# A change to a kernel

A Trainium2 kernel in Tile for eight cores. Each change is traced through the code before it is run; then its result is given, and at the end why.

## The inputs

From the reference program:

~~~python
kernel_name = 'mk_macaron_d2_jaxref_r8_ed6a13'
~~~

The reference program's inputs, by name, type and shape, before any split over the cores:

~~~text
L0_attn_x: bfloat16 [4, 256, 256]
L0_attn_Wq: bfloat16 [2048, 256]
L0_attn_Wk: bfloat16 [512, 256]
L0_attn_Wv: bfloat16 [512, 256]
L0_attn_Wo: bfloat16 [256, 2048]
L0_ffn_w_gate_up: bfloat16 [2048, 256]
L0_ffn_w_down: bfloat16 [256, 1024]
L1_attn_W_qkv: bfloat16 [768, 256]
L1_attn_W_o: bfloat16 [256, 256]
L1_ffn_gate_w: bfloat16 [8, 256]
L1_ffn_w_gate: bfloat16 [8, 256, 176]
L1_ffn_w_up: bfloat16 [8, 256, 176]
L1_ffn_w_down: bfloat16 [8, 176, 256]
L1_ffn_sw_gate: bfloat16 [256, 704]
L1_ffn_sw_up: bfloat16 [256, 704]
L1_ffn_sw_down: bfloat16 [704, 256]
L1_ffn_shared_gate_w: bfloat16 [256, 1]
~~~

## The kernel

This version passes the check below.

~~~python
import numpy as np
import ml_dtypes
from concourse import bass, mybir
from concourse.libnrt import PhysicalAddress
from concourse.replica_groups import get_dma_mask_from_physical, logical_to_physical_core_id
F32 = mybir.dt.float32
BF = mybir.dt.bfloat16
FH = mybir.dt.float16
FR = mybir.dt.float32r
ALU = mybir.AluOpType
ACT = mybir.ActivationFunctionType
AX = mybir.AxisListType
NEG = -1.0e30
TOK = ("core_a", "core_b")
def input_shard_spec():
    return {
        "L0_attn_x": (TOK, "hbm", None),
        "L0_ffn_w_down": (None, "hbm"),
        "L0_attn_Wq": ("hbm", None),
        "L0_attn_Wk": ("hbm", None),
        "L0_attn_Wv": ("hbm", None),
        "L0_attn_Wo": (None, "hbm"),
        "L1_attn_W_o": (None, "hbm"),
    }
def _tables():
    inv0 = 1.0 / 10000.0 ** (np.arange(0, 128, 2, dtype=np.float32) / 128)
    inv1 = 1.0 / 10000.0 ** (np.arange(0, 16, 2, dtype=np.float32) / 16)
    ident = np.eye(128, dtype=np.float32)
    perm0 = np.zeros((128, 128), np.float32)
    for m in range(128):
        if m < 64:
            perm0[m + 64, m] = -1.0
        else:
            perm0[m - 64, m] = 1.0
    perm1 = np.zeros((128, 128), np.float32)
    for m in range(128):
        if m % 2 == 0:
            perm1[m + 1, m] = -1.0
        else:
            perm1[m - 1, m] = 1.0
    rowm = np.zeros((128, 8), np.float32)
    for p in range(128):
        rowm[p, p // 16] = 1.0
    i = np.arange(128)[:, None]
    j = np.arange(128)[None, :]
    tri = np.where(j <= i, 0.0, NEG).astype(np.float32)
    zero = np.zeros((128, 128), np.float32)
    halves = []
    tabs = []
    for half in range(2):
        pos = np.arange(128, dtype=np.float32) + 128 * half
        f0 = np.repeat(inv0, 2)[:, None] * pos[None, :]
        f1 = np.tile(np.repeat(inv1, 2), 8)[:, None] * pos[None, :]
        m0 = tri if half == 0 else zero
        m1 = np.full((128, 128), NEG, np.float32) if half == 0 else zero
        halves.append(np.concatenate(
            [m0, tri, m1], axis=1))
        sp0 = np.roll(np.sin(f0), 64, axis=0)
        tabs.append(np.concatenate([np.cos(f0), sp0, np.cos(f1), np.sin(f1)], axis=1))
    masks = np.concatenate(halves).astype(ml_dtypes.bfloat16)
    tabs = np.concatenate(tabs).astype(np.float32)
    stat = np.concatenate([ident, perm1], axis=1).astype(np.float16)
    statf = np.concatenate([ident, perm0, np.ones((128, 128), np.float32)], axis=1).astype(np.float32)
    return masks, tabs, stat, statf, rowm, ident.astype(ml_dtypes.bfloat16)
def _peer(arm, r):
    lg = arm.logical - arm.logical % 8 + r
    ph = logical_to_physical_core_id(lg, 0, trn_type="TRN2")
    return PhysicalAddress.from_phys(ph), get_dma_mask_from_physical(arm.pa.phys, ph)
def kernel(tc, ins, outs):
    nc = tc.nc
    out = outs[0]
    POOL = mybir.EngineType.Pool
    mask_np, tab_np, stat_np, statf_np, rowm_np, identb_np = _tables()
    identb_d = nc.inline_tensor(identb_np, name="identb_tab")
    mask_d = nc.inline_tensor(mask_np, name="mask_tab")
    tab_d = nc.inline_tensor(tab_np, name="rope_tab")
    statf_d = nc.inline_tensor(statf_np, name="statf_tab")
    stat_d = nc.inline_tensor(stat_np, name="stat_tab")
    rowm_d = nc.inline_tensor(rowm_np, name="rowm_tab")
    with (
        tc.manual_schedule(engines={POOL, mybir.EngineType.SP}),
        tc.tile_pool(name="const", bufs=1) as cp,
        tc.tile_pool(name="wts", bufs=1) as wp,
        tc.tile_pool(name="work", bufs=2) as sp,
        tc.tile_pool(name="small", bufs=4) as mp,
        tc.tile_pool(name="ps", bufs=1, space=bass.MemoryType.PSUM) as pp,
    ):
        def psA(name="A"):
            return pp.tile([128, 512], F32, name=name, tag="A", bufs=4)
        def psB(name="B", dt=F32):
            return pp.tile([128, 512 if dt == F32 else 1024], dt, name=name, tag="B", bufs=3)
        def psC(name="C"):
            return pp.tile([128, 512], F32, name=name, tag="C", bufs=1)
        stat = cp.tile([128, 256], FH, name="stat")
        statf = cp.tile([128, 384], F32, name="statf")
        permr = cp.tile([128, 256], FR, name="permr")
        identb = cp.tile([128, 128], BF, name="identb")
        xin = cp.tile([128, 256], BF, name="xin")
        masks = cp.tile([128, 3 * 128], BF, name="masks")
        tabs = cp.tile([128, 4 * 128], F32, name="tabs")
        rowm = cp.tile([128, 8], F32, name="rowm")
        nGU = wp.tile([128, 8, 256], BF, name="nGU")
        nD = wp.tile([128, 2, 512], BF, name="nD")
        nQ = wp.tile([128, 8, 256], BF, name="nQ")
        nK = wp.tile([128, 2, 256], BF, name="nK")
        nV = wp.tile([128, 2, 256], BF, name="nV")
        nO = wp.tile([128, 2, 1024], BF, name="nO")
        nQKV1 = wp.tile([128, 3, 256], BF, name="nQKV1")
        nO1 = wp.tile([128, 2, 128], BF, name="nO1")
        nGW = wp.tile([8, 256], BF, name="nGW")
        ha = nc.scalar.partition_id() % 2
        nc.sync.dma_start(out=identb[:], in_=identb_d[:, :])
        nc.sync.dma_start(out=xin[:], in_=ins["L0_attn_x"][0])
        gu = ins["L0_ffn_w_gate_up"]
        half = nc.sync.partition_id() % 2
        nc.scalar.dma_start(out=nGU[:, 0:4], in_=gu[bass.ds(ha * 512, 512), :].rearrange("(b p) h -> p b h", p=128))
        nc.sync.dma_start(out=nGU[:, 4:8],
                          in_=gu[bass.ds(half * 512 + 1024, 512), :].rearrange("(b p) h -> p b h", p=128))
        nc.sync.dma_start(out=stat[:], in_=stat_d[:, :])
        nc.sync.dma_start(out=nD[:], in_=ins["L0_ffn_w_down"].rearrange("(b p) i -> p b i", p=128))
        nc.sync.dma_start(out=nK[:], in_=ins["L0_attn_Wk"].rearrange("(b p) h -> p b h", p=128))
        nc.sync.dma_start(out=nV[:], in_=ins["L0_attn_Wv"].rearrange("(b p) h -> p b h", p=128))
        nc.sync.dma_start(out=nQ[:], in_=ins["L0_attn_Wq"].rearrange("(b p) h -> p b h", p=128))
        def touch(dst, src):
            nc.vector.tensor_copy(dst, src)
        def load2():
            nc.sync.dma_start(out=statf[:], in_=statf_d[:, :])
            nc.sync.dma_start(out=tabs[:], in_=tab_d[bass.ds(half * 128, 128), :])
            nc.sync.dma_start(out=masks[:], in_=mask_d[bass.ds(half * 128, 128), :])
        def load2b():
            nc.sync.dma_start(out=nO[:], in_=ins["L0_attn_Wo"].rearrange("(b p) i -> p b i", p=128))
            for i in range(3):
                nc.sync.dma_start(out=nQKV1[:, i, :], in_=ins["L1_attn_W_qkv"][bass.ds(half * 128 + i * 256, 128), :])
            nc.sync.dma_start(out=nO1[:], in_=ins["L1_attn_W_o"].rearrange("(b p) h -> p b h", p=128))
            nc.sync.dma_start(out=nGW[:], in_=ins["L1_ffn_gate_w"][:, :])
            nc.sync.dma_start(out=rowm[:], in_=rowm_d[:, :])
            for k in range(2):
                nc.sync.dma_start(out=sgw[:, k, :], in_=ins["L1_ffn_shared_gate_w"][k * 128:(k + 1) * 128, :])
        wG = wp.tile([128, 2, 2112], BF, name="wG")
        wU = wp.tile([128, 2, 2112], BF, name="wU")
        wD = wp.tile([128, 17, 256], BF, name="wD")
        wR = wp.tile([128, 2, 9], BF, name="wR")
        sgw = wp.tile([128, 2, 1], BF, name="sgw")
        def load3(t, rn, sn):
            for k in range(2):
                nc.sync.dma_start(
                    out=t[:, k, 0:1408].rearrange("p (e i) -> p e i", e=8),
                    in_=ins[rn][:, k * 128:(k + 1) * 128, :].rearrange("e p i -> p e i"))
                nc.sync.dma_start(out=t[:, k, 1408:2112], in_=ins[sn][k * 128:(k + 1) * 128, :])
        def load4():
            nc.sync.dma_start(out=wD[:, 0:11, :],
                              in_=ins["L1_ffn_w_down"].rearrange("e i h -> (e i) h").rearrange("(c p) h -> p c h", p=128))
            sd = ins["L1_ffn_sw_down"]
            nc.sync.dma_start(out=wD[:, 11:16, :], in_=sd[0:640, :].rearrange("(c p) h -> p c h", p=128))
            nc.sync.dma_start(out=wD[0:64, 16, :], in_=sd[640:704, :])
        ident = stat[:, 0:128]
        rot0 = (permr[:, 0:128], permr[:, 128:256])
        rot1 = (ident, stat[:, 128:256])
        identf = statf[:, 0:128]
        ones = statf[:, 256:384]
        tab0 = tabs[:, 0:256].rearrange("p (a t) -> p a t", a=2)
        tab1 = tabs[:, 256:512].rearrange("p (a t) -> p a t", a=2)
        mask0 = masks[:, 0:128]
        mask1 = masks[:, 128:384]
        epsm = cp.tile([128, 1], F32, name="epsm")
        nc.gpsimd.memset(epsm[:], -0.5)
        m1 = wp.tile([128, 3072], BF, name="m1")
        m2 = wp.tile([128, 3072], BF, name="m2")
        m3 = wp.tile([128, 3072], BF, name="m3")
        o1 = wp.tile([128, 3072], BF, name="o1")
        o2 = wp.tile([128, 3072], BF, name="o2")
        o3 = wp.tile([128, 3072], BF, name="o3")
        W1, W2, W3 = (m1, o1), (m2, o2), (m3, o3)
        k0o = wp.tile([128, 512], FR, name="k0o")
        v0o = wp.tile([128, 512], FH, name="v0o")
        kv1 = wp.tile([128, 528], FH, name="kv1")
        kv1o = wp.tile([128, 528], FH, name="kv1o")
        fin = wp.tile([128, 8, 256], BF, name="fin")
        nc.vector.memset(fin[:], 0.0)
        nc.gpsimd.memset(kv1[:], 1.0)
        copy_flip = [0]
        def evac(dst, src, eng=None):
            if eng is None:
                copy_flip[0] ^= 1
                eng = copy_flip[0]
            if eng:
                nc.vector.tensor_copy(dst, src)
            else:
                nc.scalar.copy(dst, src)
        def transpose_into(dst, blocks, eng=None):
            ps = psB("tps", BF)
            for i, b in enumerate(blocks):
                nc.tensor.transpose(ps[:, i * 128:(i + 1) * 128], b, identb[:])
            evac(dst, ps[:, 0:len(blocks) * 128], eng)
        def warm(src, n):
            ps = psA("warm")
            for i in range(n):
                nc.tensor.matmul(ps[:], lhsT=ident, rhs=src, start=True, stop=True)
        def preload(fn, after):
            t = mp.tile([128, 1], F32, name="pre")
            nc.scalar.activation(t[:], after, fn)
        with tc.collective(
            replica_groups=[list(range(8))],
            shared_outs=[o1[:], o2[:], o3[:], k0o[:], v0o[:], kv1o[:], fin[:]],
            sems=8,
        ) as cc:
            def to_partner(mine, other, sem):
                for arm in tc.SwitchCoreId([POOL], n=128):
                    me = arm.logical % 8
                    pa, mk = _peer(arm, me ^ 1)
                    cc.remote_dma(other, mine, remote_sem=sem, pid=pa.pnc, routing_id=pa.rid, dma_engine_mask=mk)
                cc.wait_inc(sem, 16, acquire=[other])
            def prep1():
                for hk in range(2):
                    transpose_into(m1[:, hk * 1024:(hk + 1) * 1024],
                                   [nGU[:, b, hk * 128:(hk + 1) * 128] for b in range(8)])
                to_partner(m1[:, 0:2048], o1[:, 0:2048], cc.sems[0])
                transpose_into(m1[:, 2048:3072],
                               [nD[:, b, ic * 128:(ic + 1) * 128] for ic in range(4) for b in range(2)])
                to_partner(m1[:, 2048:3072], o1[:, 2048:3072], cc.sems[7])
                touch(statf[:, 0:1], m1[:, 3071:3072])
                load2()
            def prep2():
                for hk in range(2):
                    transpose_into(m2[:, hk * 1024:(hk + 1) * 1024],
                                   [nQ[:, b, hk * 128:(hk + 1) * 128] for b in range(8)])
                transpose_into(m2[:, 2048:3072],
                               [t[:, b, hk * 128:(hk + 1) * 128] for t in (nK, nV) for hk in range(2) for b in range(2)])
                to_partner(m2[:], o2[:], cc.sems[1])
                touch(nO[:, 0, 0:1], m2[:, 3071:3072])
                load2b()
            def prep3():
                for q in range(2):
                    transpose_into(m3[:, q * 1024:(q + 1) * 1024],
                                   [nO[:, b, hd * 128:(hd + 1) * 128] for hd in range(4 * q, 4 * q + 4) for b in range(2)], 0)
                transpose_into(m3[:, 2048:3072],
                               [nQKV1[:, b, hk * 128:(hk + 1) * 128] for hk in range(2) for b in range(3)]
                               + [nO1[:, b, :] for b in range(2)], 0)
                to_partner(m3[:], o3[:], cc.sems[2])
                touch(wU[:, 0, 0:1], m3[:, 3071:3072])
                load3(wU, "L1_ffn_w_up", "L1_ffn_sw_up")
                load4()
                ps = psB("gwps", BF)
                for k in range(2):
                    nc.tensor.transpose(ps[:, k * 8:(k + 1) * 8], nGW[:, k * 128:(k + 1) * 128], identb[0:8, 0:8])
                for k in range(2):
                    nc.scalar.copy(wR[:, k, 0:8], ps[:, k * 8:(k + 1) * 8])
                    nc.scalar.copy(wR[:, k, 8:9], sgw[:, k, :])
            def stats0(x):
                st = mp.tile([128, 6], F32, name="st")
                mv = mp.tile([128, 2], F32, name="mv")
                nc.vector.bn_stats(st[:], x)
                nc.vector.bn_aggr(mv[:], st[:])
                nm = mp.tile([128, 1], F32, name="nmean")
                nc.vector.tensor_scalar(nm[:], mv[:, 0:1], -1.0, None, ALU.mult)
                ve = mp.tile([128, 1], F32, name="ve")
                nc.gpsimd.tensor_scalar(ve[:], mv[:, 1:2], 1e-5, None, ALU.add)
                r = mp.tile([128, 1], F32, name="r")
                nc.gpsimd.tensor_tensor(r[:], ve[:], epsm[:], ALU.pow)
                return nm, r
            def stats(x, s):
                nm = mp.tile([128, 1], F32, name="nmean")
                nc.vector.tensor_scalar(nm[:], s[:], -1.0 / 256, None, ALU.mult)
                sq = sp.tile([128, 256], F32, name="sq")
                ss = mp.tile([128, 1], F32, name="ss2")
                nc.scalar.activation(sq[:], x, ACT.Square, bias=nm[:], accum_out=ss[:])
                ve = mp.tile([128, 1], F32, name="ve")
                nc.gpsimd.tensor_scalar(ve[:], ss[:], 1.0 / 256, 1e-5, ALU.mult, ALU.add)
                r = mp.tile([128, 1], F32, name="r")
                nc.gpsimd.tensor_tensor(r[:], ve[:], epsm[:], ALU.pow)
                return nm, r
            def residual(ps, c, x):
                xn = sp.tile([128, 256], F32, name="xres", bufs=3)
                s = mp.tile([128, 1], F32, name="xsum")
                nc.vector.scalar_tensor_tensor(xn[:], ps, c, x, ALU.mult, ALU.add, accum_out=s[:])
                return xn, s
            def transposed(xb, lo=None):
                ps = psB("xps", FH)
                srcs = [xb] if lo is None else [xb, lo]
                for i, t in enumerate(srcs):
                    for k in range(2):
                        nc.tensor.transpose(ps[:, (2 * i + k) * 128:(2 * i + k + 1) * 128],
                                            t[:, k * 128:(k + 1) * 128], ident)
                n = 2 * len(srcs)
                xT = sp.tile([128, n, 128], FH, name="xT%d" % n)
                nc.vector.tensor_copy(xT[:].rearrange("p k t -> p (k t)"), ps[:, 0:n * 128])
                return xT
            def centred(x, nm, split=False):
                xb = sp.tile([128, 256], FH, name="xb")
                nc.vector.tensor_scalar(xb[:], x, nm[:], None, ALU.add)
                if not split:
                    return xb, None
                xl = sp.tile([128, 256], FH, name="xl")
                nc.vector.scalar_tensor_tensor(xl[:], x, nm[:], xb[:], ALU.add, ALU.subtract)
                return xb, xl
            def ffn_head(x, nm, r):
                xb, _ = centred(x, nm)
                D = sp.tile([128, 128], FH, name="Dx")
                nc.vector.tensor_scalar(D[:], ident, r[:], None, ALU.mult)
                px = psB("xps")
                for k in range(2):
                    nc.tensor.matmul(px[:, k * 128:(k + 1) * 128], lhsT=xb[:, k * 128:(k + 1) * 128], rhs=D[:],
                                     start=True, stop=True)
                xT = sp.tile([128, 2, 128], FH, name="xTf")
                nc.vector.tensor_copy(xT[:].rearrange("p k t -> p (k t)"), px[:, 0:256])
                return xT
            def ffn(x, xT, exp_next, mid=None):
                ps_o = psC("ffo")
                hT = sp.tile([128, 8, 128], FH, name="hT")
                for q in range(2):
                    if q == 1 and mid is not None:
                        mid()
                    w = W1[q]
                    ps = [psA("ffg"), psA("ffu")]
                    for u in range(2):
                        for c in range(4):
                            for k in range(2):
                                o = k * 1024 + u * 512 + c * 128
                                nc.tensor.matmul(ps[u][:, c * 128:(c + 1) * 128], lhsT=w[:, o:o + 128],
                                                 rhs=xT[:, k, :], start=(k == 0), stop=(k == 1))
                    sg = sp.tile([128, 512], FH, name="sg")
                    nc.scalar.activation(sg[:], ps[0][:], ACT.Silu)
                    nc.vector.tensor_tensor(hT[:, 4 * q:4 * q + 4, :].rearrange("p c t -> p (c t)"),
                                            ps[1][:], sg[:], ALU.mult)
                if exp_next:
                    preload(ACT.Exp, sg[:, 0:1])
                for ic in range(8):
                    nc.tensor.matmul(ps_o[:, 0:256], lhsT=hT[:, ic, :],
                                     rhs=W1[ic // 4][:, 2048 + (ic % 4) * 256:2048 + (ic % 4 + 1) * 256],
                                     start=(ic == 0), stop=(ic == 7))
                warm(hT[:, 4:8, :].rearrange("p c t -> p (c t)"), 6)
                return residual(ps_o[:, 0:256], 0.5, x)
            def rope_tables(r, tab):
                D = sp.tile([128, 128], F32, name="Dr")
                nc.vector.tensor_scalar(D[:], identf, r[:], None, ALU.mult)
                ps = psB("rb")
                nc.tensor.matmul(ps[:, 0:128], lhsT=ones, rhs=D[:], start=True, stop=True)
                cs = sp.tile([128, 2, 128], F32, name="cs")
                nc.vector.tensor_tensor(cs[:], tab, ps[:, 0:128].unsqueeze(1).to_broadcast([128, 2, 128]), ALU.mult)
                return cs
            def rope(dst, ps, cs, rot, scale, n, dt):
                t = sp.tile([128, 2, n, 128], dt, name="rt%d" % n)
                p3 = ps.rearrange("p (n t) -> p n t", n=n)
                for a in range(2):
                    nc.vector.tensor_tensor(t[:, a], p3, cs[:, a, :].unsqueeze(1).to_broadcast([128, n, 128]), ALU.mult)
                pr = psB("rot")
                for a in range(2):
                    nc.tensor.matmul(pr[:, 0:n * 128], lhsT=rot[a], rhs=t[:, a].rearrange("p n t -> p (n t)"),
                                     start=(a == 0), stop=(a == 1))
                nc.scalar.activation(dst, pr[:, 0:n * 128], ACT.Copy, scale=scale)
            def attn0(x, nm, r):
                nc.scalar.copy(permr[:], statf[:, 0:256])
                xT = transposed(*centred(x, nm, True))
                cs = rope_tables(r, tab0)
                kT = sp.tile([128, 512], FR, name="k0", bufs=1)
                vv = sp.tile([128, 512], FH, name="v0", bufs=1)
                ps = psA("k0")
                for g in range(4):
                    for k in range(4):
                        o = 2048 + (k % 2) * 256 + (g % 2) * 128
                        nc.tensor.matmul(ps[:, g * 128:(g + 1) * 128], lhsT=W2[g // 2][:, o:o + 128], rhs=xT[:, k, :],
                                         start=(k == 0), stop=(k == 3))
                rope(kT[:], ps[:], cs, rot0, 1.0, 4, FR)
                to_partner(kT[:], k0o[:], cc.sems[3])
                ps = psA("v0")
                for s in range(2):
                    for k in range(2):
                        o = 2560 + k * 256
                        nc.tensor.matmul(ps[:, s * 256:(s + 1) * 256], lhsT=xT[:, k, :],
                                         rhs=W2[s][:, o:o + 256], start=(k == 0), stop=(k == 1))
                nc.scalar.activation(vv[:], ps[:], ACT.Copy, scale=r[:])
                to_partner(vv[:], v0o[:], cc.sems[6])
                touch(wG[:, 0, 0:2], vv[:, 0:2])
                touch(wG[:, 0, 0:2], kT[:, 0:2])
                load3(wG, "L1_ffn_w_gate", "L1_ffn_sw_gate")
                qT = [sp.tile([128, 4, 128], FR, name="qT%d" % i, bufs=1) for i in range(4)]
                def project(c4):
                    pq = psA("q0")
                    for c in range(4):
                        h = 4 * c4 + c
                        for k in range(4):
                            o = (k % 2) * 1024 + (h % 8) * 128
                            nc.tensor.matmul(pq[:, c * 128:(c + 1) * 128], lhsT=W2[h // 8][:, o:o + 128],
                                             rhs=xT[:, k, :], start=(k == 0), stop=(k == 3))
                    rope(qT[c4][:].rearrange("p c t -> p (c t)"), pq[:], cs, rot0, float(128 ** -0.5), 4, FR)
                ps_o = psC("ao")
                def unit(u):
                    g = u // 2
                    go = (g + 2) % 4
                    S = psA("S")
                    s4 = S[:].rearrange("p (h b k) -> p h b k", h=2, b=2)
                    for hh in range(2):
                        h = 2 * u + hh
                        q = qT[h // 4][:, h % 4, :]
                        o = hh * 256
                        nc.tensor.matmul(S[:, o:o + 128], lhsT=q, rhs=kT[:, g * 128:(g + 1) * 128],
                                         start=True, stop=True)
                        nc.tensor.matmul(S[:, o + 128:o + 256], lhsT=q, rhs=k0o[:, go * 128:(go + 1) * 128],
                                         start=True, stop=False)
                        nc.tensor.matmul(S[:, o + 128:o + 256], lhsT=ident, rhs=mask0, start=False, stop=True)
                    mx = mp.tile([128, 2], F32, name="mx")
                    ss = mp.tile([128, 2], F32, name="ss")
                    rs = mp.tile([128, 2], F32, name="rs")
                    P = sp.tile([128, 2, 256], FH, name="P0", bufs=3)
                    s3 = S[:].rearrange("p (h k) -> p h k", h=2)
                    nc.vector.tensor_reduce(mx[:], s3, AX.X, ALU.max, negate=True)
                    for hh in range(2):
                        nc.scalar.activation(P[:, hh, :], s3[:, hh, :], ACT.Exp, bias=mx[:, hh:hh + 1],
                                             accum_out=ss[:, hh:hh + 1])
                    nc.vector.reciprocal(rs[:], ss[:])
                    Dh = sp.tile([128, 2, 128], FH, name="Dh", bufs=3)
                    for hh in range(2):
                        nc.vector.tensor_scalar(Dh[:, hh, :], ident, rs[:, hh:hh + 1], None, ALU.mult)
                    pt = psB("pt")
                    for kb in range(2):
                        for hh in range(2):
                            nc.tensor.matmul(pt[:, kb * 256 + hh * 128:kb * 256 + (hh + 1) * 128],
                                             lhsT=P[:, hh, kb * 128:(kb + 1) * 128], rhs=Dh[:, hh, :],
                                             start=True, stop=True)
                    PT = sp.tile([128, 512], FH, name="PT0", bufs=3)
                    evac(PT[:], pt[:], u == 6)
                    ot = psB("ot")
                    nc.tensor.matmul(ot[:, 0:256], lhsT=vv[:, g * 128:(g + 1) * 128], rhs=PT[:, 0:256],
                                     start=True, stop=False)
                    nc.tensor.matmul(ot[:, 0:256], lhsT=v0o[:, go * 128:(go + 1) * 128], rhs=PT[:, 256:512],
                                     start=False, stop=True)
                    aT = sp.tile([128, 2, 128], FH, name="aT", bufs=3)
                    evac(aT[:].rearrange("p c t -> p (c t)"), ot[:, 0:256], 1)
                    for hh in range(2):
                        h = 2 * u + hh
                        nc.tensor.matmul(ps_o[:, 0:256], lhsT=aT[:, hh, :],
                                         rhs=W3[h // 8][:, (h % 8) * 256:(h % 8 + 1) * 256],
                                         start=(h == 0), stop=(h == 15))
                    if u > 4:
                        warm(P[:].rearrange("p h k -> p (h k)"), 3)
                    return PT, aT
                project(0)
                project(1)
                prep3()
                unit(0)
                unit(1)
                project(2)
                unit(2)
                unit(3)
                project(3)
                for u in range(4, 8):
                    PT, aT = unit(u)
                preload(ACT.Silu, aT[:, 1, 0:1])
                warm(PT[:], 6)
                return residual(ps_o[:, 0:256], 1.0, x)
            def attn1(x, nm, r):
                xT = transposed(centred(x, nm)[0])
                cs = rope_tables(r, tab1)
                kT, v1 = kv1[:, 0:256], kv1[:, 256:528].rearrange("p (h d) -> p h d", d=17)
                def proj(b):
                    ps = psA("qk1")
                    for c in range(2):
                        for k in range(2):
                            o = 2048 + k * 384 + b * 128
                            nc.tensor.matmul(ps[:, c * 128:(c + 1) * 128], lhsT=W3[c][:, o:o + 128], rhs=xT[:, k, :],
                                             start=(k == 0), stop=(k == 1))
                    return ps
                ps = proj(1)
                rope(kT, ps[:, 0:256], cs, rot1, 1.0, 2, FH)
                ps = psA("v1")
                for c in range(2):
                    for k in range(2):
                        o = 2048 + k * 384 + 256
                        nc.tensor.matmul(ps[:, c * 128:(c + 1) * 128], lhsT=xT[:, k, :], rhs=W3[c][:, o:o + 128],
                                         start=(k == 0), stop=(k == 1))
                nc.scalar.activation(v1[:, :, 0:16], ps[:, 0:256].rearrange("p (h d) -> p h d", d=16), ACT.Copy, scale=r[:])
                to_partner(kv1[:], kv1o[:], cc.sems[4])
                ps = proj(0)
                qT = sp.tile([128, 256], FH, name="q1T", bufs=1)
                rope(qT[:], ps[:, 0:256], cs, rot1, 0.25, 2, FH)
                qm = sp.tile([128, 8, 256], FH, name="qm", bufs=1)
                for j in range(8):
                    nc.vector.tensor_scalar(qm[:, j, :], qT[:], rowm[:, j:j + 1], None, ALU.mult)
                py = psC("y1")
                p17 = py[:, 0:272].rearrange("p (h d) -> p h d", d=17)
                pt = PT = None
                for u in range(8):
                    S = psA("S")
                    s3 = S[:].rearrange("p (h k) -> p h k", h=2)
                    for hh in range(2):
                        h = 2 * u + hh
                        c, j = h // 8, h % 8
                        o = hh * 256
                        for t, off, cc_ in ((kv1, 0, c), (kv1o, 128, 1 - c)):
                            nc.tensor.matmul(S[:, o + off:o + off + 128], lhsT=qm[:, j, c * 128:(c + 1) * 128],
                                             rhs=t[:, cc_ * 128:(cc_ + 1) * 128], start=True, stop=False)
                            nc.tensor.matmul(S[:, o + off:o + off + 128], lhsT=ident,
                                             rhs=mask1[:, off:off + 128], start=False, stop=True)
                    mx = mp.tile([128, 2], F32, name="mx")
                    P = sp.tile([128, 2, 256], FH, name="P1", bufs=3)
                    nc.vector.tensor_reduce(mx[:], s3, AX.X, ALU.max, negate=True)
                    for hh in range(2):
                        nc.scalar.activation(P[:, hh, :], s3[:, hh, :], ACT.Exp, bias=mx[:, hh:hh + 1])
                    pt = psB("pt", FH)
                    for hh in range(2):
                        for kb in range(2):
                            i = hh * 2 + kb
                            nc.tensor.transpose(pt[:, i * 128:(i + 1) * 128], P[:, hh, kb * 128:(kb + 1) * 128], ident)
                    PT = sp.tile([128, 4, 128], FH, name="PT1", bufs=3)
                    evac(PT[:].rearrange("p c t -> p (c t)"), pt[:, 0:512], u % 2 or u > 5)
                    for hh in range(2):
                        h = 2 * u + hh
                        for kb, t, ho in ((0, kv1, h), (1, kv1o, (h + 8) % 16)):
                            nc.tensor.matmul(py[:, h * 17:(h + 1) * 17], lhsT=PT[:, hh * 2 + kb, :],
                                             rhs=t[:, 256 + ho * 17:256 + (ho + 1) * 17], start=(kb == 0), stop=(kb == 1))
                preload(ACT.Silu, P[:, 1, 0:1])
                warm(PT[:].rearrange("p c t -> p (c t)"), 12)
                rsa = sp.tile([128, 16], F32, name="rsa", bufs=1)
                nc.vector.reciprocal(rsa[:], p17[:, :, 16])
                yb = sp.tile([128, 256], FH, name="yb")
                nc.vector.tensor_tensor(yb[:].rearrange("p (h d) -> p h d", h=16), p17[:, :, 0:16],
                                        rsa[:].unsqueeze(2).to_broadcast([128, 16, 16]), ALU.mult)
                yT = transposed(yb)
                ps_o = psC("a1o")
                for k in range(2):
                    nc.tensor.matmul(ps_o[:, 0:256], lhsT=yT[:, k, :], rhs=W3[k][:, 2816:3072],
                                     start=(k == 0), stop=(k == 1))
                return residual(ps_o[:, 0:256], 1.0, x)
            def moe(x, nm, r, last):
                xT = transposed(*centred(x, nm, True))
                pr = psB("rt")
                for k in range(4):
                    nc.tensor.matmul(pr[:, 0:9], lhsT=xT[:, k, :], rhs=wR[:, k % 2, :], start=(k == 0), stop=(k == 3))
                L = mp.tile([128, 9], F32, name="L")
                nc.vector.tensor_scalar(L[:], pr[:, 0:9], r[:], None, ALU.mult)
                m8 = mp.tile([128, 8], F32, name="m8")
                nc.vector.max(m8[:], L[:, 0:8])
                nb = mp.tile([128, 1], F32, name="nb")
                nc.vector.tensor_scalar(nb[:], m8[:, 0:1], m8[:, 1:2], -0.5, ALU.add, ALU.mult)
                th = mp.tile([128, 9], F32, name="th")
                nc.scalar.activation(th[:, 0:8], L[:, 0:8], ACT.Tanh, bias=nb[:])
                nc.scalar.activation(th[:, 8:9], L[:, 8:9], ACT.Tanh, scale=0.5)
                qr = mp.tile([128, 1], F32, name="qr")
                nc.vector.tensor_scalar(qr[:], r[:], 0.25, None, ALU.mult)
                cw = mp.tile([128, 9], F32, name="cw")
                nc.vector.tensor_scalar(cw[:], th[:], 1.0, qr[:], ALU.add, ALU.mult)
                nc.vector.scalar_tensor_tensor(cw[:, 0:8], L[:, 0:8], m8[:, 1:2], cw[:, 0:8], ALU.is_ge, ALU.mult)
                h = sp.tile([128, 2112], FH, name="hmoe", bufs=1)
                hT = sp.tile([128, 17, 128], FH, name="hmT", bufs=1)
                ps_o = psC("mo")
                done = [0]
                def down(upto):
                    n0, n1 = done[0], (17 if upto == 2112 else upto // 128)
                    while n0 < n1:
                        n = min(8, n1 - n0)
                        ps = psB("hT", FH)
                        full = 0
                        for i in range(n):
                            c = n0 + i
                            w = 64 if c == 16 else 128
                            nc.tensor.transpose(ps[0:w, i * 128:(i + 1) * 128], h[:, c * 128:c * 128 + w], ident)
                            full += w == 128
                        if full:
                            evac(hT[:, n0:n0 + full, :].rearrange("p c t -> p (c t)"), ps[:, 0:full * 128])
                        if full < n:
                            evac(hT[0:64, 16, :], ps[0:64, full * 128:(full + 1) * 128])
                        for i in range(n):
                            c = n0 + i
                            w = 64 if c == 16 else 128
                            nc.tensor.matmul(ps_o[:, 0:256], lhsT=hT[0:w, c, :], rhs=wD[0:w, c, :],
                                             start=(c == 0), stop=(c == 16))
                        n0 += n
                    done[0] = n0
                for j in range(6):
                    pg, pu = psA("mg"), psA("mu")
                    for w, p in ((wG, pg), (wU, pu)):
                        for k in range(2):
                            nc.tensor.matmul(p[:, 0:352], lhsT=xT[:, k, :], rhs=w[:, k, j * 352:(j + 1) * 352],
                                             start=(k == 0), stop=(k == 1))
                    sg = sp.tile([128, 352], FH, name="sgm")
                    nc.scalar.activation(sg[:], pg[:, 0:352], ACT.Silu, scale=r[:])
                    if j < 4:
                        for e in range(2):
                            nc.vector.scalar_tensor_tensor(
                                h[:, j * 352 + e * 176:j * 352 + (e + 1) * 176], pu[:, e * 176:(e + 1) * 176],
                                cw[:, 2 * j + e:2 * j + e + 1], sg[:, e * 176:(e + 1) * 176], ALU.mult, ALU.mult)
                    else:
                        nc.vector.scalar_tensor_tensor(h[:, j * 352:(j + 1) * 352], pu[:, 0:352], cw[:, 8:9], sg[:],
                                                       ALU.mult, ALU.mult)
                    if j > 0:
                        down(j * 352)
                if not last:
                    preload(ACT.Exp, sg[:, 0:1])
                down(2112)
                if not last:
                    warm(hT[:, 12:16, :].rearrange("p c t -> p (c t)"), 6)
                if last:
                    xn = sp.tile([128, 256], BF, name="xfin", bufs=1)
                    nc.vector.tensor_tensor(xn[:], ps_o[:, 0:256], x, ALU.add)
                    return xn
                return residual(ps_o[:, 0:256], 1.0, x)
            preload(ACT.Silu, epsm[:])
            nm, r = stats0(xin[:])
            xT = ffn_head(xin[:], nm, r)
            prep1()
            x1, s = ffn(xin[:], xT, True, prep2)
            nm, r = stats(x1[:], s)
            x2, s = attn0(x1[:], nm, r)
            nm, r = stats(x2[:], s)
            x3, s = ffn(x2[:], ffn_head(x2[:], nm, r), False)
            nm, r = stats(x3[:], s)
            x4, s = moe(x3[:], nm, r, False)
            nm, r = stats(x4[:], s)
            x5, s = attn1(x4[:], nm, r)
            nm, r = stats(x5[:], s)
            x6 = moe(x5[:], nm, r, True)
            for arm in tc.SwitchCoreId([POOL], n=128):
                me = arm.logical % 8
                pa, mk = _peer(arm, 0)
                cc.remote_dma(fin[:, me, :], x6[:], remote_sem=cc.sems[5], pid=pa.pnc, routing_id=pa.rid, dma_engine_mask=mk)
                if me == 0:
                    cc.wait_inc(cc.sems[5], 96, acquire=[fin[:]])
            nc.sync.dma_start(out=out.rearrange("b (h p) f -> p (b h) f", p=128), in_=fin[:])
~~~

## The check

Each version is built for the chip and then run in the instruction-level simulator with its race detector on. The run must end, and the outputs must be finite and agree with the reference within bounds. A version can fail by a data race, a semaphore race, a deadlock, NaN or inf, wrong values, a read of memory that it has not written, or a refusal by the build. The simulator fills memory that was never written with NaN and refuses most reads of bytes that still belong to an earlier tile. Tile gives a tile its slot at its first write; tiles of one tag take their slots in the order in which the code first writes them, while other ready work may be reordered; a deadlock over slots is found when the kernel is built.

## Change 1, to the kernel above

~~~diff
--- before.py
+++ after.py
@@ -192,10 +192,9 @@
             for i, b in enumerate(blocks):
                 nc.tensor.transpose(ps[:, i * 128:(i + 1) * 128], b, identb[:])
             evac(dst, ps[:, 0:len(blocks) * 128], eng)
-        def warm(src, n):
-            ps = psA("warm")
+        def warm(ps, src, n):
             for i in range(n):
-                nc.tensor.matmul(ps[:], lhsT=ident, rhs=src, start=True, stop=True)
+                nc.tensor.matmul(ps[:, 256:512], lhsT=ident, rhs=src, start=False, stop=True, skip_group_check=True)
         def preload(fn, after):
             t = mp.tile([128, 1], F32, name="pre")
             nc.scalar.activation(t[:], after, fn)
@@ -328,7 +327,7 @@
                     nc.tensor.matmul(ps_o[:, 0:256], lhsT=hT[:, ic, :],
                                      rhs=W1[ic // 4][:, 2048 + (ic % 4) * 256:2048 + (ic % 4 + 1) * 256],
                                      start=(ic == 0), stop=(ic == 7))
-                warm(hT[:, 4:8, :].rearrange("p c t -> p (c t)"), 6)
+                warm(ps_o, hT[:, 6:8, :].rearrange("p c t -> p (c t)"), 12)
                 return residual(ps_o[:, 0:256], 0.5, x)
             def rope_tables(r, tab):
                 D = sp.tile([128, 128], F32, name="Dr")
@@ -432,21 +431,17 @@
                                          rhs=W3[h // 8][:, (h % 8) * 256:(h % 8 + 1) * 256],
                                          start=(h == 0), stop=(h == 15))
                     if u > 4:
-                        warm(P[:].rearrange("p h k -> p (h k)"), 3)
+                        warm(ps_o, P[:, 1, :], 6)
                     return PT, aT
                 project(0)
                 project(1)
                 prep3()
-                unit(0)
-                unit(1)
                 project(2)
-                unit(2)
-                unit(3)
                 project(3)
-                for u in range(4, 8):
+                for u in range(8):
                     PT, aT = unit(u)
                 preload(ACT.Silu, aT[:, 1, 0:1])
-                warm(PT[:], 6)
+                warm(ps_o, PT[:, 256:512], 12)
                 return residual(ps_o[:, 0:256], 1.0, x)
             def attn1(x, nm, r):
                 xT = transposed(centred(x, nm)[0])
@@ -509,17 +504,18 @@
                             nc.tensor.matmul(py[:, h * 17:(h + 1) * 17], lhsT=PT[:, hh * 2 + kb, :],
                                              rhs=t[:, 256 + ho * 17:256 + (ho + 1) * 17], start=(kb == 0), stop=(kb == 1))
                 preload(ACT.Silu, P[:, 1, 0:1])
-                warm(PT[:].rearrange("p c t -> p (c t)"), 12)
                 rsa = sp.tile([128, 16], F32, name="rsa", bufs=1)
                 nc.vector.reciprocal(rsa[:], p17[:, :, 16])
                 yb = sp.tile([128, 256], FH, name="yb")
                 nc.vector.tensor_tensor(yb[:].rearrange("p (h d) -> p h d", h=16), p17[:, :, 0:16],
                                         rsa[:].unsqueeze(2).to_broadcast([128, 16, 16]), ALU.mult)
+                ps_o = psC("a1o")
+                warm(ps_o, PT[:, 2:4, :].rearrange("p c t -> p (c t)"), 12)
                 yT = transposed(yb)
-                ps_o = psC("a1o")
                 for k in range(2):
                     nc.tensor.matmul(ps_o[:, 0:256], lhsT=yT[:, k, :], rhs=W3[k][:, 2816:3072],
                                      start=(k == 0), stop=(k == 1))
+                warm(ps_o, yT[:].rearrange("p c t -> p (c t)"), 12)
                 return residual(ps_o[:, 0:256], 1.0, x)
             def moe(x, nm, r, last):
                 xT = transposed(*centred(x, nm, True))
@@ -588,7 +584,7 @@
                     preload(ACT.Exp, sg[:, 0:1])
                 down(2112)
                 if not last:
-                    warm(hT[:, 12:16, :].rearrange("p c t -> p (c t)"), 6)
+                    warm(ps_o, hT[:, 14:16, :].rearrange("p c t -> p (c t)"), 12)
                 if last:
                     xn = sp.tile([128, 256], BF, name="xfin", bufs=1)
                     nc.vector.tensor_tensor(xn[:], ps_o[:, 0:256], x, ALU.add)
~~~

### Trace

1. The hunks in order.
 - `warm` now takes a PSUM tile and writes `ps[:, 256:512]` with `start=False, stop=True, skip_group_check=True`. It takes no "A" slot.
 - ffn: 12 warm matmuls into `ps_o` ("ffo", tag C), rhs `hT[:, 6:8, :]`.
 - attn0 units 5 to 7: 6 warms each into `ps_o` ("ao"), rhs `P[:, 1, :]`.
 - attn0 order: projects 0 and 1, `prep3()`, projects 2 and 3, units 0 to 7. The final warm uses `PT[:, 256:512]`, 12 times.
 - attn1: the warm on `PT` moves after `yb`. `ps_o = psC("a1o")` is named before it, 12 warms write the tile, then come `transposed(yb)`, the two output matmuls and 12 more warms on `yT`.
 - moe: 12 warms into `ps_o` ("mo"), rhs `hT[:, 14:16, :]`.

2. Shapes. `ident` is fp16 [128, 128]. `hT[:, 6:8, :]`, `P[:, 1, :]`, `PT[:, 256:512]`, `PT[:, 2:4, :]`, `yT` (2×128) and `hT[:, 14:16, :]` are each fp16 with 256 columns. The output has 256 fp32 columns, bytes 1024 to 2047 of one 2 KiB bank. These operands are legal, and each rhs is written before its use: ffn's q=1 writes hT 4 to 7, and moe's chunks 14 and 15 are full 128-wide chunks evacuated by `down`. Closed.

3. PSUM slots. Tags A, B and C use 4+3+1 = 8 banks, unchanged. Removing "warm" from A only takes claimants away. Can the reordered attn0 starve A? Its first writes are k0, v0, four q0, then eight S. Each q0 is released by `rope`'s two multiplies, and each S by its max and two Exps. `qT0` to `qT3` are separate names with `bufs=1`, each with its own slot as before. Closed.

4. Does moving units 0 and 1 cut off a wait or feed? `prep3` writes `m3` and receives `o3` through `cc.sems[2]`; units read `W3[h // 8]` after that in code order. The units issue nothing on Pool or SP, so the manual order on those queues is still k0, v0, load3 wG, then prep3's transfers and loads. `unit` calls `evac` with an explicit engine (`u == 6`, `1`), so `copy_flip` is unaffected. Closed.

5. The written bits in ffn. `ic == 0` carries `start=True`, which clears the whole bank and sets columns 0:256. The Trainium skill's PSUM page says a matmul without the first flag overwrites where the bit is clear and adds where it is set. Thus the first warm overwrites 256:512, and the other 11 add finite numbers. Columns 0:256 keep their bits, and the warms clear nothing. Could a warm run ahead of `ic == 0`? Its rhs needs hT of q=1, and it follows in code order on the same tile and engine, whose same-bank accesses keep queue order. Closed.

6. attn0. `start=(h == 0)` occurs once, in unit 0. The first warm is in unit 5: columns 256:512 have clear bits, so it overwrites. Later warms add: units 5, 6, 7 give 18, the last call 12, 30 in all. `P` is an exponential after max subtraction, at most about 1, so the sums stay finite. Interleaving warms with h=12 to 15 does not touch columns 0:256 or their bits. Closed.

7. moe, first call. `start=(c == 0)` clears the bank, the warm follows `down(2112)`, and the bits of 256:512 are clear. Closed in the same manner.

8. Same bank, PE against VectorE: `residual` reads `ps_o[:, 0:256]` after the warms into 256:512. Disjoint columns still collide by the Trainium skill's PSUM page. Tile serializes any two engines on a bank within a tensor, so the residual waits for the last warm. This costs time only. Closed.

9. attn1, first warm. Is there a start matmul on "a1o" before it? The lines are:
`ps_o = psC("a1o")`
`warm(ps_o, PT[:, 2:4, :]..., 12)`
`yT = transposed(yb)`
followed by the matmul with `start=(k == 0)`. No start precedes the warm, so the bits are whatever the preceding tile in that single C bank left.

10. The preceding tile is `py = psC("y1")`. Its matmuls write `py[:, h * 17:(h + 1) * 17]` with `start=(kb == 0)`. For h=0 the columns are 0:17; for h=7, 119:136; for h=15, 255:272. Each start clears the bits of all 512 columns and sets its own 17. After h=15, kb=0, the set bits are 255 to 271, and kb=1 keeps them. Nothing else writes the bank: `reciprocal` and the `yb` multiply only read it, and VectorE cannot change bits.

11. Slot hand-over: can "a1o" take the bank? `py`'s last readers are the reciprocal and the multiply into `yb`, both before the warm in code. The first warm is the first write of "a1o" and waits for their release. No cycle arises, and no race.

12. The first warm then covers columns 256 to 511. Columns 272 to 511 have clear bits and are overwritten. Columns 256 to 271 have set bits, so the matmul adds to the stored value. That value is head 15's output dims 1 to 15 and its row sum, written under tile `y1`, never under "a1o". The accumulate is a read of 16 columns still holding another tile's data.

13. Does it alter results? Columns 256:512 of "a1o" are never read by the residual; the k=0 start clears the bank, and 0:256 is then written properly. The stale values are finite, so neither wrong values nor NaN follow in the output. The fault is the read itself. The check refuses a read of bytes that still belong to an earlier tile and follows the written bits, so an accumulate onto set bits is such a read. `skip_group_check=True` concerns the group check and gives these bytes no new owner.

14. The second attn1 warm, with `yT`, follows the start matmul at k=0: bits in 256:512 are clear again, so it overwrites first. Closed.

15. Weighing. Slots, shapes, order and the other warms close. The open place is the first attn1 warm: 16 columns, 256 to 271, are accumulated onto `y1`'s bytes on every schedule, because both tiles share the one C bank and head 15 sets those bits last. The doubt left is whether the simulator counts the accumulate as a read when the sum is never consumed; if not, the version passes with right values. The forecast is a refused read of another tile's data.

Verdict before the run: it reads memory that it has not written, or goes out of bounds (chance of passing: 36 in 100).

### Result

The version read memory that it had not written, or went out of bounds.

~~~text
concourse.bass_interp.WorkerFailure: Worker process crashed during simulation: 5 (exit code 1), 6 (exit code 1), 7 (exit code 1), 8 (exit code 1)
Worker 5 raised RuntimeError: Attempt to read data for psum tensor a1o_2258 (id: 106) accessed memory that's potentially conflicting with
- y1_2051 (line 93, id: 89)
(The other workers' errors are in this exception's `raised`, and on stderr.)
~~~

## Trying a fix

Steps 9 to 13 found it: `a1o_2258` is the tile of attn1's first warm, `y1_2051` the conflicting one. Columns 256 to 271 need their bits cleared before the first add, so only that call's first matmul takes the start flag.

~~~diff
--- before.py
+++ after.py
@@ -193,7 +193,8 @@
                 nc.tensor.transpose(ps[:, i * 128:(i + 1) * 128], b, identb[:])
             evac(dst, ps[:, 0:len(blocks) * 128], eng)
-        def warm(ps, src, n):
+        def warm(ps, src, n, first=False):
             for i in range(n):
-                nc.tensor.matmul(ps[:, 256:512], lhsT=ident, rhs=src, start=False, stop=True, skip_group_check=True)
+                nc.tensor.matmul(ps[:, 256:512], lhsT=ident, rhs=src, start=(first and i == 0), stop=True,
+                                 skip_group_check=True)
         def preload(fn, after):
             t = mp.tile([128, 1], F32, name="pre")
@@ -511,5 +512,5 @@
                                         rsa[:].unsqueeze(2).to_broadcast([128, 16, 16]), ALU.mult)
                 ps_o = psC("a1o")
-                warm(ps_o, PT[:, 2:4, :].rearrange("p c t -> p (c t)"), 12)
+                warm(ps_o, PT[:, 2:4, :].rearrange("p c t -> p (c t)"), 12, True)
                 yT = transposed(yb)
                 for k in range(2):
~~~

The first warm now clears the bank's bits and overwrites columns 256 to 511; the other 11 add to `a1o`'s own numbers. No output sum is open then, and `k == 0` starts columns 0 to 255 afterwards. Every other warm keeps `start=False`, so no live group is cleared. Banks stay at 8. The remaining risk is a fault in attn1's second warm or the later moe that the crash hid. Chance of passing: 90 in 100.

The patched version passed the check.

The run confirms that clearing the bits at attn1's first warm is enough, and that neither the second attn1 warm nor the later moe hid another fault; the patched version was not run on a chip. The patch cures the fault: the first warm overwrites columns 256 to 511 instead of adding to another tile's data. It gives up none of the change's warms or reordering, and every other warm follows a start matmul on its own tile. Line 93 of the message is the `return` in `psC`, which makes every tile of tag C; the tile's name `y1_2051`, not the line, singles out `y1`.

## Why change 1 failed

The rule is on the Trainium skill's PSUM page: a start flag clears the written bits of the whole bank, a matmul then sets those of its own columns, and a matmul without the flag adds wherever a bit is set. The simulator counts that add as a read. Before the change, `warm` wrote its own "A" tile with `start=True`, and the first write of `a1o` was the output matmul with `start=(k == 0)`.

On a chip the same add would leave finite leftovers in columns 256 to 271 of `a1o`. `residual` takes only `ps_o[:, 0:256]`, which the later `start=(k == 0)` matmul rewrites, so only the checker objects (not run).

The trace in hindsight. Steps 9, 10 and 12 decided it, and they hold: no start precedes the first warm, head 15 leaves columns 255 to 271 set, and 256 to 271 are added to.

The results settle step 15's doubt: the simulator counts the accumulate as a read though the sum is never consumed. `skip_group_check=True` did not exempt the bytes, as step 13 said, and the patched version passes with that flag still in place.

To carry over. When a matmul without a start flag becomes the first write of a PSUM tile, find which of its columns the slot's earlier tiles left with written bits; adding there reads their data even if the sum is never used.
